# A change to a kernel

A Trainium2 kernel in Tile for eight cores. Each change is traced through the code before it is run; then its result is given, and at the end why.

## The inputs

From the reference program:

~~~python
kernel_name = 'mk_macaron_d1_jaxref_r4_05bff1'
~~~

The reference program's inputs, by name, type and shape, before any split over the cores:

~~~text
L0_attn_x: bfloat16 [2, 2048, 256]
L0_attn_Wp: bfloat16 [256, 40]
L0_attn_bp: bfloat16 [40]
L0_attn_Wv: bfloat16 [256, 256]
L0_attn_Wo: bfloat16 [256, 256]
L0_ffn_attn_nw: bfloat16 [256]
L0_ffn_attn_nb: bfloat16 [256]
L0_ffn_wg: bfloat16 [256, 8]
L0_ffn_inter_w: bfloat16 [8, 256, 1024]
L0_ffn_inter_b: bfloat16 [8, 1024]
L0_ffn_output_w: bfloat16 [8, 1024, 256]
L0_ffn_output_b: bfloat16 [8, 256]
L0_ffn_res_inter_w: bfloat16 [256, 1024]
L0_ffn_res_inter_b: bfloat16 [1024]
L0_ffn_res_output_w: bfloat16 [1024, 256]
L0_ffn_res_output_b: bfloat16 [256]
L0_ffn_res_coef: bfloat16 [256, 2]
~~~

## The kernel

This version passes the check below. Parts that the changes do not touch are left out, as marked.

~~~python
import concourse.bass as bass
import concourse.tile as tile
from concourse import mybir
from concourse.replica_groups import get_cc_xor_peer_info
F32 = mybir.dt.float32
F16 = mybir.dt.float16
BF16 = mybir.dt.bfloat16
I32 = mybir.dt.int32
U32 = mybir.dt.uint32
ALU = mybir.AluOpType
ACT = mybir.ActivationFunctionType
AX = mybir.AxisListType
# ... lines 13 to 22 left out
class Kernel:
    def __init__(self, tc, ins, outs):
        self.tc, self.nc, self.ins, self.out = tc, tc.nc, ins, outs[0]
    def constants(self, cp):
# ... lines 27 to 33 left out
        def column(lo, n, name, eng):
            src = ins[name][:] if len(ins[name].shape) == 1 else ins[name][0, :]
            eng.dma_start(out=self.colb[:, lo:lo + n], in_=src.rearrange("(k p) -> p k", p=128))
# ... lines 37 to 50 left out
        def load_late(lo, hi):
            for t, src in late_loads[lo:hi]:
# ... lines 53 to 67 left out
        self.wo = load("wo", [128, 2, 256], ins["L0_attn_Wo"].rearrange("(k p) n -> p k n", p=128), late=True)
        ones = cp.tile([128, 128], F32, name="ones")
        nc.gpsimd.memset(ones[:], 1.0)
        def tile(name, shape, dt=F32, fill=None):
            t = cp.tile(shape, dt, name=name)
            if fill is not None:
                nc.gpsimd.memset(t[:], fill)
            return t
# ... lines 76 to 79 left out
        def ramp(ap, step, n, base=0, mult=0):
            nc.gpsimd.iota(ap, pattern=[[step, n]], base=base, channel_multiplier=mult, allow_small_or_imprecise_dtypes=True)
        self.fill = cp.tile([128, 512], BF16, name="fill")
        nc.vector.memset(self.fill[:], 0.5)
        self.idb = select("idb", BF16, ALU.is_equal)
# ... lines 85 to 92 left out
        self.id16 = select("id16", F16, ALU.is_equal)
# ... lines 94 to 105 left out
        self.gh = tile("gh", [128, 2, 10], F16)
        self.gl = tile("gl", [128, 2, 10], F16)
# ... lines 108 to 115 left out
        def setup_gate(ps):
            def step0():
                nc.gpsimd.tensor_copy(bcol[:], self.colb[:, 2:4].unsqueeze(2).to_broadcast([128, 2, 128]))
            def step1():
                nc.vector.tensor_tensor(out=gw[:], in0=self.wgc[:], in1=self.colb[:, 0:2].unsqueeze(2).to_broadcast([128, 2, 10]), op=ALU.mult)
            def step2():
                nc.vector.tensor_copy(self.g0h[:], gw[:])
            def step3():
                nc.vector.tensor_tensor(out=self.g0l[:], in0=gw[:], in1=self.g0h[:], op=ALU.subtract)
            def step4():
                self.pm = ps.tile([128, 2, 10], F32, name="pm", tag="po", bufs=2)
                for t, g in enumerate((self.g0h, self.g0l)):
# ... lines 128 to 136 left out
        def centre_gate():
            nc.vector.scalar_tensor_tensor(out=gc[:], in0=self.csum[:].unsqueeze(1).to_broadcast([128, 2, 10]), scalar=-1.0 / 256.0, in1=gw[:],
                                           op0=ALU.mult, op1=ALU.add)
            nc.vector.tensor_copy(self.gh[:], gc[:])
            nc.vector.tensor_tensor(out=self.gl[:], in0=gc[:], in1=self.gh[:], op=ALU.subtract)
# ... lines 142 to 148 left out
        def constants_late():
# ... lines 150 to 153 left out
            ramp(self.row[0:32, 129:130], 0, 1, mult=128)
            ramp(self.nrow[:, 129:130], 0, 1, mult=-128)
            ramp(io32[:], 1, 32)
            ramp(jcol[:], 0, 1, mult=1)
# ... lines 158 to 181 left out
        def setup_wcol(ps):
            pw = ps.tile([128, 128], F16, name="pw", tag="sm")
            nc.tensor.transpose(pw[:], wf[:].rearrange("p a f -> p (a f)"), self.id16[:])
            nc.vector.tensor_copy(self.wcol[:], pw[:, 0:1])
        self.setup_wcol = setup_wcol
    def stat_tiles(self, sp):
        self.st = sp.tile([128, 4, 6], F32, name="st")
        self.mv = sp.tile([128, 4, 2], F32, name="mv")
        self.sq = sp.tile([128, 2, 4], F32, name="sq")
        self.rs = sp.tile([128, 2, 4], F32, name="rs")
        self.nms = sp.tile([128, 4], F32, name="nms")
# ... lines 193 to 195 left out
    def ag(self, i):
        self.nc.vector.bn_aggr(out=self.mv[:, i, :], in_=self.st[:, i, :])
    def eps(self, lo, hi, e):
        nc = self.nc
        nc.vector.tensor_scalar(out=self.sq[:, e, lo:hi], in0=self.mv[:, lo:hi, 1], scalar1=self.epsr[:, e:e + 1], scalar2=None, op0=ALU.add)
    def pow(self, lo, hi, e):
        self.nc.gpsimd.tensor_tensor(out=self.rs[:, e, lo:hi], in0=self.sq[:, e, lo:hi], in1=self.half[:, lo:hi], op=ALU.pow)
    def neg_mean(self, lo, hi, e):
        self.nc.vector.scalar_tensor_tensor(out=self.nms[:, lo:hi], in0=self.mv[:, lo:hi, 0], scalar=-1.0, in1=self.rs[:, e, lo:hi],
                                            op0=ALU.mult, op1=ALU.mult)
    def spin(self, n, cols=512):
        spun = self.pool.tile([128, 512], F32, name="spun", tag="ph", bufs=3)
        for _ in range(n):
            self.nc.tensor.matmul(spun[:, 0:cols], lhsT=self.fill[:, 0:128], rhs=self.fill[:, 0:cols], start=True, stop=True)
    def load_table(self, func):
        self.nc.scalar.activation(out=self.dum[:, 1:2], in_=self.dum[:, 0:1], func=func)
    def normed(self, z16, xt, i, e):
        self.nc.scalar.activation(out=z16[:, i, :], in_=xt[:, i, :], func=ACT.Identity, scale=self.rs[:, e, i:i + 1], bias=self.nms[:, i:i + 1])
    def send_z(self, cc, n, z16, i):
        zv = self.zall[n][:, :].rearrange("(b r i p) c -> b i p r c", b=2, r=8, p=128)
        return cc.remote_dma_broadcast_einops(zv[i // 2, i % 2], z16[:, i, :], remote_sem=self.sems[3 * n], repeat="R p c -> S p R c", exact_deps=True)
    def route(self, sp, cc, n, lg, lo, hi):
        nc = self.nc
        if lo == 0:
# ... lines 220 to 224 left out
        t, T = slice(lo, hi), hi - lo
        lgs, oh = self.lgs[:, t, :], self.oh[:, t, :]
        rs_all = self.rs[:, 1, t].unsqueeze(2).to_broadcast([128, T, 10])
        if n == 0:
            nc.vector.tensor_tensor(out=lgs, in0=lg[:], in1=rs_all, op=ALU.mult)
        else:
            nc.vector.tensor_tensor(out=lgs, in0=lg[:], in1=self.lx[:, t, :], op=ALU.add)
            nc.vector.tensor_tensor(out=lgs, in0=lgs, in1=rs_all, op=ALU.mult)
        shift = self.gt[:] if n == 0 else self.bw[:].unsqueeze(1).to_broadcast([128, T, 10])
        nc.vector.tensor_tensor(out=lgs, in0=lgs, in1=shift, op=ALU.add)
        nc.vector.tensor_reduce(out=self.mx[:, t, 0], in_=lgs[:, :, 0:8], axis=AX.X, op=ALU.max)
        nc.vector.tensor_tensor(out=oh, in0=lgs[:, :, 0:8], in1=self.mx[:, t, 0:1].to_broadcast([128, T, 8]), op=ALU.is_equal)
        nc.vector.tensor_tensor(out=oh, in0=oh, in1=self.rev8[:].unsqueeze(1).to_broadcast([128, T, 8]), op=ALU.mult)
        nc.vector.tensor_reduce(out=self.vme[:, t], in_=oh, axis=AX.X, op=ALU.max)
        for b in range(lo // 2, hi // 2):
            self.inc_v += cc.remote_dma_broadcast_einops(self.vall[n][:, b, :, :], self.vme[:, 2 * b:2 * b + 2], remote_sem=self.sems[3 * n + 1],
                                                         repeat="R p f -> S p R f")
    def front(self, sp, pp, cc, xt):
        nc = self.nc
        z16 = sp.tile([128, 4, 256], F16, name="z16")
        xp = pp.tile([128, 2, 512], BF16, name="xp", tag="tr", bufs=2)
        for i in range(4):
            for k in range(2):
                nc.tensor.transpose(xp[:, k, i * 128:(i + 1) * 128], xt[:, i, k * 128:(k + 1) * 128], self.idb[:])
        xs = sp.tile([128, 2, 512], BF16, name="xs")
        def half(h):
            nc.scalar.activation(out=xs[:, :, h * 256:(h + 1) * 256], in_=xp[:, :, h * 256:(h + 1) * 256], func=ACT.Copy)
        gate = self.setup_gate(pp)
        bn, ag = self.bn, self.ag
        eps, nm, pw = lambda lo, hi: self.eps(lo, hi, 1), lambda lo, hi: self.neg_mean(lo, hi, 1), lambda lo, hi: self.pow(lo, hi, 1)
# ... lines 255 to 266 left out
        self.normed(z16, xt, 0, 1)
        self.inc_z = self.send_z(cc, 0, z16, 0)
# ... lines 269 to 278 left out
        self.normed(z16, xt, 1, 1)
        self.inc_z += self.send_z(cc, 0, z16, 1)
        lg = pp.tile([128, 4, 10], F32, name="lg", tag="sm")
        for i in range(4):
            for t, g in enumerate((self.g0h, self.g0l)):
                for k in range(2):
                    nc.tensor.matmul(lg[:, i, :], lhsT=xs[:, k, i * 128:(i + 1) * 128], rhs=g[:, k, :], start=t == 0 and k == 0, stop=t == 1 and k == 1)
# ... lines 286 to 289 left out
        for i in (2, 3):
            self.normed(z16, xt, i, 1)
        self.gt = sp.tile([128, 4, 10], F32, name="gt")
        nc.vector.tensor_tensor(out=self.gt[:], in0=self.csum[:].unsqueeze(1).to_broadcast([128, 4, 10]),
                                in1=self.nms[:].unsqueeze(2).to_broadcast([128, 4, 10]), op=ALU.mult)
        nc.vector.tensor_tensor(out=self.gt[:], in0=self.gt[:], in1=self.bw[:].unsqueeze(1).to_broadcast([128, 4, 10]), op=ALU.add)
        self.constants_route()
        return z16, lg
    def ffn(self, sp, pp, cc, n, xt, z16, lg, finish):
# ... lines 299 to 301 left out
        mv, rs, nms, cols = self.mv, self.rs, self.nms, self.cols
        self.route(sp, cc, n, lg, 0 if n == 0 else 2, 4)
# ... lines 304 to 306 left out
        for i in (2, 3):
            self.inc_z += self.send_z(cc, n, z16, i)
# ... lines 309 to 312 left out
        zt = [pp.tile([128, 512], F16, name="zt", tag="tr", bufs=2) for _ in range(2)]
        for i in range(4):
            for k in range(2):
                nc.tensor.transpose(zt[k][:, i * 128:(i + 1) * 128], z16[:, i, k * 128:(k + 1) * 128], self.id16[:])
            if n == 1 and i < 3:
                self.spin(1)
        at16 = sp.tile([128, 2, 512], F16, name="at16")
        def affine(dst, src, k, eng):
            if eng is nc.scalar:
                nc.scalar.activation(out=dst, in_=src, func=ACT.Identity, scale=cols[:, k:k + 1], bias=cols[:, 2 + k:3 + k])
            else:
                nc.vector.tensor_scalar(out=dst, in0=src, scalar1=cols[:, k:k + 1], scalar2=cols[:, 2 + k:3 + k], op0=ALU.mult, op1=ALU.add)
        self.spin(3 if n == 0 else 4)
# ... lines 326 to 332 left out
        def res1(m):
            ph = pp.tile([128, 512], F32, name="ph", bufs=3)
            for k in range(2):
                nc.tensor.matmul(ph[:], lhsT=self.rw1[:, k, m * 128:(m + 1) * 128], rhs=at16[:, k, :], start=k == 0, stop=k == 1)
            nc.scalar.activation(out=hr[:, m, :], in_=ph[:], func=ACT.Gelu_apprx_tanh, bias=cols[:, 12 + m:13 + m])
        pos = []
        def res2(h):
            pos.append(pp.tile([128, 2, 256], F32, name="pr", tag="tr", bufs=2))
# ... lines 341 to 345 left out
        vt = pp.tile([32, 128], F32, name="vt", tag="sm")
# ... lines 347 to 350 left out
        nc.vector.tensor_tensor_scan(out=cum[:], data0=mt[:], data1=self.zero[:], initial=0.0, op0=ALU.add, op1=ALU.add)
        res1(0)
        if n == 1:
            self.spin(2)
        pb = pp.tile([32, 2], F32, name="pb", tag="sm")
# ... lines 356 to 359 left out
        nc.gpsimd.tensor_scalar(out=nrow[:, 0:128], in0=cum[:], scalar1=-1.0, scalar2=0.0, op0=ALU.mult, op1=ALU.add)
        nc.vector.tensor_copy(row[0:32, 0:128], cum[:])
        nc.vector.tensor_scalar(out=g1[0:32, :], in0=self.io16[:], scalar1=pb[:, 0:1], scalar2=None, op0=ALU.is_ge)
        nc.vector.tensor_scalar(out=row[0:32, 128:129], in0=pb[:, 0:1], scalar1=-1.0, scalar2=None, op0=ALU.mult)
# ... lines 364 to 370 left out
        for c in range(4):
            sel = pp.tile([128, 130], F32, name="sel", tag="tr" if c < 2 else "po", bufs=2)
# ... lines 373 to 377 left out
        for c, sel in enumerate(sels):
            nc.vector.tensor_scalar(out=junk[:], in0=sel[:, 0:128], scalar1=sel[:, 128:129], scalar2=None,
                                    op0=ALU.is_le, op1=ALU.add, accum_out=ct[:, c:c + 1])
            nc.vector.tensor_tensor(out=tok[:, c:c + 1], in0=sel[:, 129:130], in1=ct[:, c:c + 1], op=ALU.add)
# ... lines 382 to 400 left out
        pc = pp.tile([32, 8], F32, name="pc", tag="sm")
# ... lines 402 to 411 left out
        def load_part(h):
            t0, T = parts[h]
            for k in range(2):
                xt_ = pp.tile([128, 256], F16, name="xet", tag="tr", bufs=2)
                for u in range(T):
                    nc.tensor.transpose(xt_[:, u * 128:(u + 1) * 128], xe[:, t0 + u, k * 128:(k + 1) * 128], self.id16[:])
                affine(ae[:, k, t0 * 128:(t0 + T) * 128], xt_[:, 0:T * 128], k, nc.scalar if k == 0 and h == 0 else nc.vector)
        def first(h, m):
            t0, T = parts[h]
            t = slice(t0 * 128, (t0 + T) * 128)
            ph = pp.tile([128, 256], F32, name="pf", tag="ph", bufs=3)
            for k in range(2):
                nc.tensor.matmul(ph[:, 0:T * 128], lhsT=self.ew1[:, k, m * 128:(m + 1) * 128], rhs=ae[:, k, t], start=k == 0, stop=k == 1)
            nc.scalar.activation(out=he[:, m, t], in_=ph[:, 0:T * 128], func=ACT.Gelu_apprx_tanh, bias=cols[:, 4 + m:5 + m])
        yv = yall[:, :].rearrange("(r i p) c -> i p r c", i=4, p=128)
        inc_y = 0
        def send_y(h):
            t0, T = parts[h]
            inc = 0
            for u in range(T):
                c = t0 + u
                nc.vector.tensor_tensor(out=ye[:, c, :], in0=pse[h][:, u, :], in1=self.eb2[:], op=ALU.add)
# ... lines 434 to 436 left out
        def seconds(h, k):
            t0, T = parts[h]
            if k == 0:
                pse[h] = pp.tile([128, 2, 256], F32, name="po", bufs=2)
# ... lines 441 to 444 left out
        pl = pp.tile([128, 4, 8], F32, name="pl", tag="sm")
        def places(lo, hi):
            for i in range(lo, hi):
# ... lines 448 to 455 left out
        nc.vector.tensor_tensor(out=lsel[:], in0=pl[:], in1=oho[:], op=ALU.mult)
        loc = sp.tile([128, 4], F32, name="loc")
        nc.vector.tensor_reduce(out=loc[:], in_=lsel[:], axis=AX.X, op=ALU.add)
        sl = sp.tile([128, 4], F32, name="sl")
        nc.vector.tensor_scalar(out=sl[:], in0=vme[:], scalar1=-512.0, scalar2=4096.0, op0=ALU.mult, op1=ALU.add)
        slot = sp.tile([128, 4], U32, name="slot")
        nc.vector.scalar_tensor_tensor(out=slot[:], in0=loc[:], scalar=511.0, in1=sl[:], op0=ALU.min, op1=ALU.add)
        nc.vector.tensor_reduce(out=mx[:, :, 1], in_=lgs[:, :, 8:10], axis=AX.X, op=ALU.max)
        es = sp.tile([128, 4, 10], F32, name="es")
        nc.vector.tensor_tensor(out=es[:, :, 0:8], in0=lgs[:, :, 0:8], in1=mx8, op=ALU.subtract)
        nc.vector.tensor_tensor(out=es[:, :, 8:10], in0=lgs[:, :, 8:10], in1=mx[:, :, 1:2].to_broadcast([128, 4, 2]), op=ALU.subtract)
        bsc = sp.tile([128, 4, 2], F32, name="bsc")
        nc.vector.tensor_scalar(out=bsc[:, :, 0], in0=rs[:, 0, :], scalar1=0.5, scalar2=1.0, op0=ALU.mult, op1=ALU.add)
        nc.vector.scalar_tensor_tensor(out=bsc[:, :, 1], in0=mv[:, :, 0], scalar=-0.5, in1=rs[:, 0, :], op0=ALU.mult, op1=ALU.mult)
        base = sp.tile([128, 4, 256], F32, name="base")
        for i in range(4):
            nc.gpsimd.tensor_scalar(out=base[:, i, :], in0=xt[:, i, :], scalar1=bsc[:, i, 0:1], scalar2=bsc[:, i, 1:2], op0=ALU.mult, op1=ALU.add)
        for m in range(2, 27):
            if m in (5, 12):
                load_part(1 if m == 5 else 2)
            if m < 24:
                first(m // 8, m % 8)
            if m > 2:
                h, k = (m - 3) // 8, (m - 3) % 8
                seconds(h, k)
                if k == 7:
                    inc_y += send_y(h)
        nc.scalar.activation(out=es[:], in_=es[:], func=ACT.Exp)
        sm = sp.tile([128, 4, 2], F32, name="sms")
        nc.vector.tensor_reduce(out=sm[:, :, 0], in_=es[:, :, 0:8], axis=AX.X, op=ALU.add)
        nc.vector.tensor_reduce(out=sm[:, :, 1], in_=es[:, :, 8:10], axis=AX.X, op=ALU.add)
        nc.vector.reciprocal(sm[:], sm[:])
        hc0 = sp.tile([128, 4], F32, name="hc0")
        wm = sp.tile([128, 4], F32, name="wm")
        nc.vector.scalar_tensor_tensor(out=hc0[:], in0=es[:, :, 8], scalar=0.5, in1=sm[:, :, 1], op0=ALU.mult, op1=ALU.mult)
        nc.vector.scalar_tensor_tensor(out=wm[:], in0=es[:, :, 9], scalar=0.5, in1=sm[:, :, 1], op0=ALU.mult, op1=ALU.mult)
        nc.vector.tensor_tensor(out=wm[:], in0=wm[:], in1=sm[:, :, 0], op=ALU.mult)
        nc.vector.scalar_tensor_tensor(out=wm[:], in0=loc[:], scalar=512.0, in1=wm[:], op0=ALU.is_lt, op1=ALU.mult)
        for i in range(4):
            nc.vector.scalar_tensor_tensor(out=base[:, i, :], in0=self.rb2[:], scalar=hc0[:, i:i + 1], in1=base[:, i, :],
                                           op0=ALU.mult, op1=ALU.add)
        if n == 0:
            self.setup_lead(sp, pp)
        res2(0)
        if n == 0:
# ... lines 501 to 507 stand in the diff
            nc.gpsimd.indirect_dma_start(out=me[:, i, :], out_offset=None, in_=yall[:, :],
                                         in_offset=bass.IndirectOffsetOnAxis(ap=slot[:, i:i + 1], axis=0))
        for i in range(4):
            mine(i)
        for i in range(4):
            nc.vector.scalar_tensor_tensor(out=base[:, i, :], in0=pos[i // 2][:, i % 2, :], scalar=hc0[:, i:i + 1], in1=base[:, i, :],
                                           op0=ALU.mult, op1=ALU.add)
        finish(me, wm, base)
    def setup_lead(self, sp, pp):
        nc = self.nc
        pm = pp.tile([128, 512], F32, name="pm2", tag="ph", bufs=3)
        self.wvc = sp.tile([128, 2, 256], F16, name="wvc")
        self.wpc = sp.tile([128, 2, 40], F16, name="wpc")
        for w, o, wc, n in ((self.wp, 256, self.wpc, 40), (self.wv, 0, self.wvc, 256)):
            for k in range(2):
                nc.tensor.matmul(pm[:, o:o + n], lhsT=self.ones256b[:], rhs=w[:, k, :], start=k == 0, stop=k == 1)
        pms = sp.tile([128, 296], F32, name="pms")
# ... lines 525 to 530 stand in the diff
        for k in range(2):
# ... lines 532 to 537 stand in the diff
        pv = pp.tile([128, 512], F32, name="pv", tag="ph", bufs=3)
        pa = pp.tile([128, 40], F32, name="pa", tag="sm")[:] if apart else pv[:, 256:296]
        for k in range(2):
            nc.tensor.matmul(pa, lhsT=hts[:, k, :], rhs=self.wpc[:, k, :], start=k == 0, stop=k == 1)
        for k in range(2):
            nc.tensor.matmul(pv[:, 0:256], lhsT=hts[:, k, :], rhs=self.wvc[:, k, :], start=k == 0, stop=k == 1)
        return pv, pa
    def lead_values(self, pv, i, eng):
        nc, rs = self.nc, self.rs[:, 0, i:i + 1]
        out, src = self.snd[i // 2][:, :, i % 2, 0:32], pv[0][:, 0:256].rearrange("p (h d) -> p h d", h=8)
        if eng is nc.scalar:
            nc.scalar.activation(out=out, in_=src, func=ACT.Copy, scale=rs)
        else:
            nc.vector.tensor_scalar(out=out, in0=src, scalar1=rs, scalar2=None, op0=ALU.mult)
    def lead_paths(self, sp, pv, i):
        nc = self.nc
        lin = sp.tile([128, 40], F32, name="lin", bufs=2)
        nc.vector.scalar_tensor_tensor(out=lin[:], in0=pv[1], scalar=self.rs[:, 0, i:i + 1], in1=self.bp[:], op0=ALU.mult, op1=ALU.add)
        nc.scalar.activation(out=self.snd[i // 2][:, :, i % 2, 33:38], in_=lin[:].rearrange("p (h d) -> p h d", h=8), func=ACT.Tanh, scale=0.5)
    def exchange_heads(self, cc, b):
        part = self.rcv[:, 16 * b:16 * b + 16, :]
        s = self.sems[(6, 12)[b]]
        inc = cc.remote_dma_broadcast_einops(part.rearrange("p (r i) f -> p r (i f)", r=8), self.snd[b][:].rearrange("p s i f -> p s (i f)"),
                                             remote_sem=s, rearrange="R P S F -> S P R F")
        cc.wait_inc(s, inc, acquire=[part])
    def exchange_back(self, cc, b):
        s = self.sems[(7, 13)[b]]
        inc = cc.remote_dma_broadcast_einops(self.cr[b][:].rearrange("p r i d -> p r (i d)"),
                                             self.cs[:, 16 * b:16 * b + 16, :].rearrange("p (s i) d -> p s (i d)", s=8),
                                             remote_sem=s, rearrange="R P S F -> S P R F")
        cc.wait_inc(s, inc, acquire=[self.cr[b][:]])
    def turned_heads(self, sp, i, name):
        cta = sp.tile([128, 2, 4, 32], F16, name=name, bufs=2)
        self.nc.vector.tensor_copy(cta[:], self.cr[i // 2][:, :, i % 2, :].rearrange("p (k r) d -> p k r d", k=2))
        return cta
    def attend(self, sp, pp, ppool, cc):
        nc, kf, kt, qt, rcv, cs = self.nc, self.kf, self.kt, self.qt, self.rcv, self.cs
        offs = [0, 512, 1024, 896]
        def features(eng, lo, n):
            t = slice(lo, lo + n)
            for d in range(5):
                w = 1 << d
                eng.tensor_tensor(out=kf[:, t, w:2 * w], in0=kf[:, t, 0:w],
                                  in1=rcv[:, t, 33 + d:34 + d].to_broadcast([128, n, w]), op=ALU.mult)
        def flip(t0, n, pk):
            for x in range(n):
                nc.tensor.transpose(pk[0:32, x, :], kf[:, t0 + x, :], self.id16[:])
        def take(t0, n, pk, x=0):
            nc.vector.tensor_copy(qt[0:32, t0:t0 + n, :], pk[0:32, x:x + n, :])
        def keys(t0, n, eng):
            eng.tensor_scalar(out=kt[0:32, t0:t0 + n, :], in0=qt[0:32, t0:t0 + n, :], scalar1=self.wcol[0:32, :], scalar2=0.0, op0=ALU.mult, op1=ALU.add)
        def bounded(step):
            if step == 0:
                self.okc = sp.tile([128, 2], F32, name="okc")
                nc.vector.tensor_reduce(out=self.okc[:, 0:1], in_=rcv[:, :, 33:38], axis=AX.XY, op=ALU.max, apply_absolute_value=True)
                self.okh = sp.tile([128, 1], F16, name="okh")
                nc.vector.tensor_scalar(out=self.okh[:], in0=self.okc[:, 0:1], scalar1=1.0, scalar2=None, op0=ALU.is_le)
            elif step == 1:
                t = pp.tile([1, 1], F32, name="tp")
                nc.tensor.matmul(t[:], lhsT=self.okh[:], rhs=self.ones16[:], start=True, stop=True)
                self.okn = sp.tile([1, 1], I32, name="okn")
                nc.vector.tensor_copy(self.okn[:], t[:])
            else:
                self.bounded = nc.values_load(self.okn[:], engines=self.branching, min_val=0, max_val=128)
        chunks = []
        for nb, (b, Q) in enumerate(self.order):
            chunks += [(nb, "a"), (nb, "b")] + [(nb, c) for c in range(0, 4 * Q, 2)]
        state, psum = {}, {}
        avs = pp.tile([128, 2, 4, 64], F32, name="av", bufs=1)
        def score(n):
# ... lines 608 to 611 left out
            def mm(dst, j, lo):
                nc.tensor.matmul(dst, lhsT=kt[:, j, :], rhs=qall[:, lo:512], start=True, stop=True)
            s = psum[n] = pp.tile([128, 2, 512], F32, name="s", bufs=3)
# ... lines 615 to 618 left out
            elif c == "b":
                mm(s[:, 0, 0:256], q0 + 2, 256)
            else:
                for u in range(2):
                    mm(s[:, u, :], 16 * b + c + u, 0)
        def exponent(n):
            nb, c = chunks[n]
            if nb not in state:
                state[nb] = (ppool.tile([128, 12, 512], F16, name="full"), ppool.tile([128, 1280], F16, name="diag"))
            full, diag = state[nb]
            s = psum.pop(n)
            if c == "a":
                nc.scalar.activation(out=diag[:, 0:1024], in_=s[:].rearrange("p a q -> p (a q)"), func=ACT.Exp)
                for t in (0, 1, 3):
                    nc.vector.tensor_tensor(out=diag[:, offs[t]:offs[t] + 128], in0=diag[:, offs[t]:offs[t] + 128], in1=self.causal[:], op=ALU.mult)
            elif c == "b":
                nc.scalar.activation(out=diag[:, 1024:1280], in_=s[:, 0, 0:256], func=ACT.Exp)
                nc.vector.tensor_tensor(out=diag[:, 1024:1152], in0=diag[:, 1024:1152], in1=self.causal[:], op=ALU.mult)
            else:
                nc.scalar.activation(out=full[:, c:c + 2, :], in_=s[:], func=ACT.Exp)
        def values(n):
            nb, c = chunks[n]
            b, Q = self.order[nb]
            full, diag = state[nb]
            first = n == 0 or chunks[n - 1][0] != nb
            final = n == len(chunks) - 1 or chunks[n + 1][0] != nb
            todo = []
            if c == "a" or c == "b":
                for t in ((0, 1, 3) if c == "a" else (2,)):
                    for i in range(t, 4):
                        o = offs[t] + (i - t) * 128
                        todo.append((i, diag[:, o:o + 128], 4 * Q + t))
            else:
                todo = [(i, full[:, c + u, i * 128:(i + 1) * 128], c + u) for u in range(2) for i in range(4)]
            av = avs[:, nb % 2]
            for x, (i, lhs, jj) in enumerate(todo):
                nc.tensor.matmul(av[:, i, 0:33], lhsT=lhs, rhs=rcv[:, 16 * b + jj, 0:33], start=first and x == 0,
                                 stop=final and x == len(todo) - 1, skip_group_check=True)
            if final:
                q0 = 16 * b + 4 * Q
                rc = ppool.tile([128, 4, 1], F32, name="rc")
# ... lines 660 to 739 stand in the diff
            take(t0, 4, pk)
            keys(t0, 4, eng)
        flipped(12, nc.vector)
        flipped(0, nc.vector, "s")
        score(0)
        score(1)
        steps = {0: lambda: flipped(4, nc.vector), 1: lambda: flipped(8, nc.vector)}
# ... lines 747 to 761 stand in the diff
                score(n + 2)
            else:
                spun = pp.tile([128, 256], F32, name="tp")
                for _ in range(4):
                    nc.tensor.matmul(spun[:], lhsT=self.fill[:, 0:128], rhs=self.fill[:, 0:256], start=True, stop=True)
            if n in (0, 1):
                steps[n]()
            if n > 1:
                values(n - 2)
            if n > 1 and n in steps:
                steps[n]()
            if n > 1 and chunks[n - 2][0] == 3 and chunks[n - 1][0] == 4:
                with self.tc.If(self.bounded < 128):
                    self.attend_shifted(sp, pp, 0)
                self.exchange_back(cc, 0)
        values(N - 2)
        values(N - 1)
    def attend_shifted(self, sp, pp, b):
        nc, tc, kt, qt, rcv, cs = self.nc, self.tc, self.kt, self.qt, self.rcv, self.cs
        at = sp.tile([128, 2048], F32, name="at")
        nc.gpsimd.iota(at[:], pattern=[[1, 2048]], base=0, channel_multiplier=0, allow_small_or_imprecise_dtypes=True)
        last = sp.tile([128, 16], F32, name="last")
        nc.gpsimd.iota(last[:], pattern=[[128, 16]], base=0, channel_multiplier=1, allow_small_or_imprecise_dtypes=True)
        low = sp.tile([128, 2048], F32, name="low")
        top = sp.tile([128, 2], F32, name="top")
        row = sp.tile([128, 16, 128], F16, name="prow")
        turned = sp.tile([128, 16, 128], F16, name="pturn")
        with tc.For_i(0, 16) as j:
            nc.vector.tensor_scalar(out=low[:], in0=at[:], scalar1=last[:, bass.ds(j, 1)], scalar2=-3e38, op0=ALU.is_gt, op1=ALU.mult)
            for x in range(8):
                t = pp.tile([128, 256], F32, name="tp")
                nc.tensor.matmul(t[:], lhsT=qt[:, bass.ds(j + 16 * b, 1), :].rearrange("f o t -> f (o t)"),
                                 rhs=kt[:, 16 * b + 2 * x:16 * b + 2 * x + 2, :].rearrange("f o t -> f (o t)"), start=True, stop=True)
                part = low[:, x * 256:(x + 1) * 256]
                nc.vector.tensor_tensor(out=part, in0=t[:], in1=part, op=ALU.add)
            nc.vector.tensor_reduce(out=top[:, 0:1], in_=low[:], axis=AX.X, op=ALU.max)
            nc.vector.tensor_scalar(out=top[:, 1:2], in0=top[:, 0:1], scalar1=-1.0, scalar2=None, op0=ALU.mult)
            nc.scalar.activation(out=row[:].rearrange("p a k -> p (a k)"), in_=low[:], func=ACT.Exp, bias=top[:, 1:2])
            for g in range(4):
                t = pp.tile([128, 4, 128], F16, name="tp")
                for x in range(4):
                    nc.tensor.transpose(t[:, x, :], row[:, 4 * g + x, :], self.id16[:])
                nc.vector.tensor_copy(turned[:, 4 * g:4 * g + 4, :], t[:])
            av = pp.tile([128, 33], F32, name="tp")
# ... lines 806 to 808 left out
            nc.vector.tensor_scalar(out=cs[:, bass.ds(j + 16 * b, 1), :].rearrange("p o f -> p (o f)"), in0=av[:, 0:32], scalar1=top[:, 1:2],
                                    scalar2=None, op0=ALU.mult)
    def gate_products(self, out, cts):
        for t, g in enumerate((self.wgh, self.wgl)):
            for k in range(2):
                self.nc.tensor.matmul(out, lhsT=cts[:, k, :], rhs=g[:, k, :], start=t == 0 and k == 0, stop=t == 1 and k == 1)
    def merge(self, sp, pp, cc, xo):
        nc, z16 = self.nc, self.z16
        self.exchange_back(cc, 1)
        lg = pp.tile([128, 2, 10], F32, name="lg", tag="sm")
        ctss, sums = {}, {}
        for i in (2, 3):
            sums[i] = pp.tile([128, 256], F32, name="pq", tag="po", bufs=2)
            for k, part in enumerate((self.h16, self.l16)):
                nc.tensor.matmul(sums[i][:], lhsT=self.id16[:], rhs=part[:, i, :], start=k == 0, stop=False)
        self.spin(4)
        ctas = {i: self.turned_heads(sp, i, "cta") for i in (2, 3)}
        for i in (2, 3):
            pt = pp.tile([128, 2, 128], F16, name="pt", tag="tr", bufs=2)
            for k in range(2):
                nc.tensor.transpose(pt[:, k, :], ctas[i][:, k, :, :].rearrange("p r d -> p (r d)"), self.id16[:])
            ctss[i] = sp.tile([128, 2, 128], F16, name="cts", bufs=4)
            if i == 2:
                nc.scalar.activation(out=ctss[i][:], in_=pt[:], func=ACT.Copy)
            else:
                nc.vector.tensor_copy(ctss[i][:], pt[:])
        for i in (2, 3):
            for k in range(2):
                nc.tensor.matmul(sums[i][:], lhsT=ctss[i][:, k, :], rhs=self.wo[:, k, :], start=False, stop=k == 1)
            nc.vector.bn_stats(out=self.st[:, i, :], in_=sums[i][:])
        for i in (2, 3):
            self.ag(i)
            self.gate_products(lg[:, i - 2, :], ctss[i])
        self.eps(2, 4, 1)
        self.pow(2, 4, 1)
        self.neg_mean(2, 4, 1)
        for i in (2, 3):
            nc.scalar.activation(out=z16[:, i, :], in_=sums[i][:], func=ACT.Identity, scale=self.rs[:, 1, i:i + 1], bias=self.nms[:, i:i + 1])
        def keep():
            for i in (2, 3):
                nc.vector.tensor_copy(xo[:, i, :], sums[i][:])
        self.spin(4)
        return z16, lg, keep
    def to_rank_0(self, cc, every, part):
        for arm in self.tc.SwitchCoreId([mybir.EngineType.Pool], n=128):
            r = arm.logical % 8
            for i in part:
                s = self.sems[8 + i]
                if r:
                    to = get_cc_xor_peer_info(arm.logical, r)
                    cc.remote_dma(every[:, r, i, :], every[:, 0, i, :], remote_sem=s, pid=to.peer_pid, routing_id=to.peer_routing_id,
                                  dma_engine_mask=to.peer_dma_mask)
                else:
                    inc = sum(get_cc_xor_peer_info(arm.logical ^ x, x).peer_dma_mask.bit_count() for x in range(1, 8))
                    cc.wait_inc(s, inc, acquire=[every[:, 1:8, i, :]])
    def run(self):
        nc, tc = self.nc, self.tc
        eng = mybir.EngineType
        order = dict(engines={eng.PE, eng.Activation, eng.DVE, eng.Pool})
        self.order = [(0, 3), (0, 0), (0, 2), (0, 1), (1, 0), (1, 3), (1, 1), (1, 2)]
        with tc.sbuf_pool(name="cp", bufs=1) as cp, tc.sbuf_pool(name="sp", bufs=1) as sp:
            self.zall = [nc.dram_tensor("zall%d" % n, [4096, 256], F16) for n in range(2)]
            self.yall = [nc.dram_tensor("yall%d" % n, [4096, 256], F16) for n in range(2)]
            self.vall = [cp.tile([128, 2, 8, 2], F32, name="vall%d" % n) for n in range(2)]
            self.snd = [cp.tile([128, 8, 2, 38], F16, name="snd%d" % b) for b in range(2)]
            self.rcv = cp.tile([128, 32, 38], F16, name="rcv")
            self.cs = cp.tile([128, 32, 32], F16, name="cs")
            self.cr = [cp.tile([128, 8, 2, 32], F16, name="cr%d" % b) for b in range(2)]
            self.kf = cp.tile([128, 32, 32], F16, name="kf")
            self.kt = cp.tile([128, 32, 128], F16, name="kt")
            self.qt = cp.tile([128, 32, 128], F16, name="qt")
# ... lines 880 to 886 stand in the diff
            self.h16 = cp.tile([128, 4, 256], F16, name="h16")
            self.l16 = cp.tile([128, 4, 256], F16, name="l16")
            shared = [a[:, :] for a in self.zall + self.yall] + [v[:] for v in self.vall]
            shared += [self.rcv[:], every[:]] + [c[:] for c in self.cr]
            with tc.collective(replica_groups=GROUPS, shared_outs=shared, sems=14) as cc:
                self.sems = cc.sems
                with tc.psum_pool(name="psf0", bufs=1, reuse_waits="tile") as pp, tc.manual_schedule(**order):
                    self.stat_tiles(sp)
                    self.pool = pp
                    self.constants(cp)
                    nc.vector.memset(self.dum[:], 0.0)
                    self.load_table(ACT.Gelu_apprx_tanh)
                    z16, lg = self.front(sp, pp, cc, self.xbf)
                    def finish0(me, wm, base):
                        def total(i):
                            nc.vector.scalar_tensor_tensor(out=x1[:, i, :], in0=me[:, i, :], scalar=wm[:, i:i + 1], in1=base[:, i, :],
                                                           op0=ALU.mult, op1=ALU.add)
                        bn, ag = lambda i: self.bn(x1, i), self.ag
                        def root(lo, hi):
                            self.eps(lo, hi, 0)
                            self.pow(lo, hi, 0)
                        def half(i):
                            nc.scalar.activation(out=self.h16[:, i, :], in_=x1[:, i, :], func=ACT.Copy)
                        turn = lambda i: self.lead_turn(sp, pp, i)
                        product = lambda t: self.lead_product(pp, t)
                        values = lambda pv, i: self.lead_values(pv, i, nc.scalar)
                        paths = lambda pv, i: self.lead_paths(sp, pv, i)
                        total(0)
                        half(0)
                        bn(0)
                        t0 = turn(0)
                        p0 = product(t0)
                        total(1)
                        half(1)
                        ag(0)
                        bn(1)
                        t1 = turn(1)
                        p1 = product(t1)
                        ag(1)
                        root(0, 2)
                        total(2)
# ... lines 928 to 939 left out
                        nc.gpsimd.tensor_copy(self.h16[:, 3, :], x1[:, 3, :])
# ... lines 941 to 949 left out
                    self.ffn(sp, pp, cc, 0, self.xbf, z16, lg, finish0)
                    self.exchange_heads(cc, 1)
                with tc.psum_pool(name="psa", bufs=1, reuse_waits="tile") as pp, tc.sbuf_pool(name="pp", bufs=2) as ppool, tc.manual_schedule(**order):
                    self.branching = mybir.ALL_ENGINES
                    self.attend(sp, pp, ppool, cc)
                    with tc.If(self.bounded < 128):
                        self.attend_shifted(sp, pp, 1)
                    self.load_table(ACT.Gelu_apprx_tanh)
                with tc.psum_pool(name="psf1", bufs=1, reuse_waits="tile") as pp, tc.manual_schedule(**order):
                    self.pool = pp
                    z16, lg, self.keep = self.merge(sp, pp, cc, x2)
                    o = self.out.rearrange("b (r i p) d -> b i p r d", r=8, p=128)
                    def finish1(me, wm, base):
                        for part in ((0, 1, 2, 3),):
                            for i in part:
                                nc.vector.scalar_tensor_tensor(out=every[:, 0, i, :], in0=me[:, i, :], scalar=wm[:, i:i + 1], in1=base[:, i, :],
                                                               op0=ALU.mult, op1=ALU.add)
                            self.to_rank_0(cc, every, part)
# ... lines 968 to 972 left out
                    self.ffn(sp, pp, cc, 1, x2, z16, lg, finish1)
def kernel(tc, ins, outs):
    Kernel(tc, ins, outs).run()
~~~

## The check

Each version is built for the chip and then run in the instruction-level simulator with its race detector on. The run must end, and the outputs must be finite and agree with the reference within bounds. A version can fail by a data race, a semaphore race, a deadlock, NaN or inf, wrong values, a read of memory that it has not written, or a refusal by the build. The simulator fills memory that was never written with NaN and refuses most reads of bytes that still belong to an earlier tile. Tile gives a tile its slot at its first write; tiles of one tag take their slots in the order in which the code first writes them, while other ready work may be reordered; a deadlock over slots is found when the kernel is built. The race detector takes semaphore waits and drains, with what follows from them, as order. Queue order serves between TensorE's matmuls and transposes, except in the row-tile case below; on another engine it does not order a compute instruction's write after an earlier compute instruction's read, whatever the distance. It also counts as data races, when nothing orders them, two engines on one PSUM bank and 32-partition quadrant, reads included; two matmuls from different row tiles of one tiling mode into one bank and quadrant; and two Pool instructions in which different Q7 cores both read or both write the same 16 partitions, the cores being counted from each operand's start partition. A wait on an engine's compute instruction covers its earlier compute instructions. Most reads of SBUF or PSUM bytes last written under another tensor's name are refused, padding included.

## Change 1, to the kernel above

~~~diff
--- before.py
+++ after.py
@@ -501,7 +501,8 @@
             self.setup_wcol(pp)
         res2(1)
         if n == 0:
-            self.spin(8)
+            self.project_gate(sp, pp)
+            self.spin(4)
         cc.wait_inc(s_y, inc_y, acquire=[yall[:, :]])
         me = sp.tile([128, 4, 256], F16, name="me")
         def mine(i):
@@ -525,6 +526,22 @@
         nc.scalar.activation(out=pms[:], in_=pm[:, 0:296], func=ACT.Copy)
         for w, o, wc, n in ((self.wp, 256, self.wpc, 40), (self.wv, 0, self.wvc, 256)):
             nc.gpsimd.tensor_tensor(out=wc[:], in0=w[:], in1=pms[:, o:o + n].unsqueeze(1).to_broadcast([128, 2, n]), op=ALU.subtract)
+    def project_gate(self, sp, pp):
+        nc = self.nc
+        t = pp.tile([128, 2, 256], BF16, name="wt", tag="ph", bufs=3)
+        for j in range(2):
+            for k in range(2):
+                nc.tensor.transpose(t[:, k, j * 128:(j + 1) * 128], self.wo[:, j, k * 128:(k + 1) * 128], self.idb[:])
+        wot = sp.tile([128, 2, 256], BF16, name="wot")
+        nc.scalar.activation(out=wot[:], in_=t[:], func=ACT.Copy)
+        self.spin(2)
+        t = pp.tile([128, 2, 10], F32, name="wg", tag="sm")
+        for j in range(2):
+            for m, g in enumerate((self.gh, self.gl)):
+                for k in range(2):
+                    nc.tensor.matmul(t[:, j, :], lhsT=wot[:, k, j * 128:(j + 1) * 128], rhs=g[:, k, :], start=m == 0 and k == 0, stop=m == 1 and k == 1)
+        nc.vector.tensor_copy(self.wgh[:], t[:])
+        nc.vector.tensor_tensor(out=self.wgl[:], in0=t[:], in1=self.wgh[:], op=ALU.subtract)
     def lead_turn(self, sp, pp, i):
         nc = self.nc
         ht = pp.tile([128, 2, 128], F16, name="ht", tag="tr", bufs=2)
@@ -532,6 +549,7 @@
             nc.tensor.transpose(ht[:, k, :], self.h16[:, i, k * 128:(k + 1) * 128], self.id16[:])
         hts = sp.tile([128, 2, 128], F16, name="hts", bufs=4)
         nc.scalar.activation(out=hts[:], in_=ht[:], func=ACT.Copy)
+        self.hts[i] = hts
         return hts
     def lead_product(self, pp, hts, apart=False):
         nc = self.nc
@@ -660,80 +678,59 @@
                 nc.vector.reciprocal(rc[:], av[:, :, 32:33])
                 nc.vector.tensor_tensor(out=cs[:, q0:q0 + 4, :], in0=av[:, :, 0:32], in1=rc[:].to_broadcast([128, 4, 32]), op=ALU.mult)
         def x_logits(step):
-            if step < 4:
-                part = (self.h16, self.l16)[step // 2]
+            if step < 2:
                 t = pp.tile([128, 2, 256], F16, name="tp")
                 for u in range(2):
-                    i = 2 * (step % 2) + u
                     for k in range(2):
-                        nc.tensor.transpose(t[:, k, u * 128:(u + 1) * 128], part[:, i, k * 128:(k + 1) * 128], self.id16[:])
-                if step % 2 == 0:
-                    self.xs2[step // 2] = sp.tile([128, 2, 512], F16, name="xs2%d" % (step // 2))
-                lo = 256 * (step % 2)
-                nc.vector.tensor_copy(self.xs2[step // 2][:, :, lo:lo + 256], t[:])
-            elif step < 6:
-                t = pp.tile([128, 2, 10], F32, name="tp")
-                terms = [(self.xs2[0], self.gh), (self.xs2[0], self.gl), (self.xs2[1], self.gh)]
-                for u in range(2):
-                    i = 2 * (step - 4) + u
-                    for m, (x, g) in enumerate(terms):
-                        for k in range(2):
-                            nc.tensor.matmul(t[:, u, :], lhsT=x[:, k, i * 128:(i + 1) * 128], rhs=g[:, k, :],
-                                             start=m == 0 and k == 0, stop=m == 2 and k == 1)
-                nc.vector.tensor_copy(self.lx[:, 2 * (step - 4):2 * (step - 4) + 2, :], t[:])
-            elif step == 6:
-                t = pp.tile([128, 2, 256], BF16, name="tp")
-                for j in range(2):
-                    for k in range(2):
-                        nc.tensor.transpose(t[:, k, j * 128:(j + 1) * 128], self.wo[:, j, k * 128:(k + 1) * 128], self.idb[:])
-                self.wot = sp.tile([128, 2, 256], BF16, name="wot")
-                nc.vector.tensor_copy(self.wot[:], t[:])
+                        nc.tensor.transpose(t[:, k, u * 128:(u + 1) * 128], self.l16[:, 2 * step + u, k * 128:(k + 1) * 128], self.id16[:])
+                if step == 0:
+                    self.xl = sp.tile([128, 2, 512], F16, name="xl")
+                nc.vector.tensor_copy(self.xl[:, :, 256 * step:256 * step + 256], t[:])
             else:
                 t = pp.tile([128, 2, 10], F32, name="tp")
-                for j in range(2):
-                    for m, g in enumerate((self.gh, self.gl)):
+                for u in range(2):
+                    i = 2 * (step - 2) + u
+                    high, low = self.hts[i], self.xl[:, :, i * 128:(i + 1) * 128]
+                    for m, (x, g) in enumerate(((high, self.gh), (high, self.gl), (low, self.gh))):
                         for k in range(2):
-                            nc.tensor.matmul(t[:, j, :], lhsT=self.wot[:, k, j * 128:(j + 1) * 128], rhs=g[:, k, :],
-                                             start=m == 0 and k == 0, stop=m == 1 and k == 1)
-                nc.vector.tensor_copy(self.wgh[:], t[:])
-                nc.vector.tensor_tensor(out=self.wgl[:], in0=t[:], in1=self.wgh[:], op=ALU.subtract)
+                            nc.tensor.matmul(t[:, u, :], lhsT=x[:, k, :], rhs=g[:, k, :], start=m == 0 and k == 0, stop=m == 2 and k == 1)
+                nc.vector.tensor_copy(self.lx[:, 2 * (step - 2):2 * (step - 2) + 2, :], t[:])
         own = {}
         def merge_0(step):
-            i = step % 2
-            if step < 2:
-                if step == 0:
-                    self.z16 = sp.tile([128, 4, 256], F16, name="z16")
-                cta = self.turned_heads(sp, i, "cta")
-                t = pp.tile([128, 2, 128], F16, name="tp")
-                for k in range(2):
-                    nc.tensor.transpose(t[:, k, :], cta[:, k, :, :].rearrange("p r d -> p (r d)"), self.id16[:])
-                own[i] = sp.tile([128, 2, 128], F16, name="cts", bufs=4)
-                nc.vector.tensor_copy(own[i][:], t[:])
-            elif step < 4:
+            if step == 0:
+                self.z16 = sp.tile([128, 4, 256], F16, name="z16")
+                t = pp.tile([128, 2, 2, 128], F16, name="tp")
+                for i in range(2):
+                    cta = self.turned_heads(sp, i, "cta")
+                    for k in range(2):
+                        nc.tensor.transpose(t[:, i, k, :], cta[:, k, :, :].rearrange("p r d -> p (r d)"), self.id16[:])
+                own["t"] = sp.tile([128, 2, 2, 128], F16, name="ctt")
+                nc.vector.tensor_copy(own["t"][:], t[:])
+            elif step < 3:
+                i = step - 1
                 t = pp.tile([128, 256], F32, name="tp")
                 for k, part in enumerate((self.h16, self.l16)):
                     nc.tensor.matmul(t[:], lhsT=self.id16[:], rhs=part[:, i, :], start=k == 0, stop=False)
                 for k in range(2):
-                    nc.tensor.matmul(t[:], lhsT=own[i][:, k, :], rhs=self.wo[:, k, :], start=False, stop=k == 1)
+                    nc.tensor.matmul(t[:], lhsT=own["t"][:, i, k, :], rhs=self.wo[:, k, :], start=False, stop=k == 1)
                 nc.vector.tensor_copy(self.x2[:, i, :], t[:])
                 self.bn(self.x2, i)
                 self.ag(i)
                 self.eps(i, i + 1, 1)
                 self.pow(i, i + 1, 1)
-            elif step < 6:
-                self.neg_mean(i, i + 1, 1)
-                nc.vector.tensor_scalar(out=self.z16[:, i, :], in0=self.x2[:, i, :], scalar1=self.rs[:, 1, i:i + 1], scalar2=self.nms[:, i:i + 1],
-                                        op0=ALU.mult, op1=ALU.add)
+                nc.gpsimd.tensor_tensor(out=self.nms[:, i:i + 1], in0=self.mv[:, i:i + 1, 0], in1=self.rs[:, 1, i:i + 1], op=ALU.mult)
+            elif step < 5:
+                i = step - 3
+                nc.gpsimd.tensor_scalar(out=self.z16[:, i, :], in0=self.x2[:, i, :], scalar1=self.rs[:, 1, i:i + 1], scalar2=self.nms[:, i:i + 1],
+                                        op0=ALU.mult, op1=ALU.subtract)
                 inc = self.send_z(cc, 1, self.z16, i)
                 self.inc_z = inc if i == 0 else self.inc_z + inc
-            elif step == 6:
+            elif step == 5:
                 own["lg"] = pp.tile([128, 2, 10], F32, name="tp")
                 for u in range(2):
-                    self.gate_products(own["lg"][:, u, :], own[u])
+                    self.gate_products(own["lg"][:, u, :], own["t"][:, u, :, :])
             else:
                 self.route(sp, cc, 1, own["lg"], 0, 2)
-        features(nc.vector, 12, 4)
-        features(nc.gpsimd, 0, 12)
         def flipped(t0, eng, tag="tp"):
             pk = pp.tile([128, 4, 128], F16, name="tp") if tag == "tp" else pp.tile([128, 4, 128], F16, name="pk", tag="s", bufs=3)
             flip(t0, 4, pk)
@@ -747,15 +744,15 @@
         features(nc.gpsimd, 16, 16)
         nc.gpsimd.tensor_tensor(out=self.l16[:], in0=self.x1[:], in1=self.h16[:], op=ALU.subtract)
         for x in range(4):
-            steps[(3, 5, 6, 7)[x]] = lambda x=x: flipped(16 + 4 * x, nc.gpsimd)
-        for x in range(8):
-            steps[(12, 13, 14, 15, 18, 19, 24, 25)[x]] = lambda x=x: x_logits(x)
+            steps[(3, 5, 7, 13)[x]] = lambda x=x: flipped(16 + 4 * x, nc.gpsimd)
+        for x in range(4):
+            steps[(12, 14, 19, 24)[x]] = lambda x=x: x_logits(x)
         N = len(chunks)
         steps[8] = lambda: bounded(0)
-        steps[10] = lambda: bounded(1)
-        steps[17] = lambda: bounded(2)
-        for x in range(8):
-            steps[26 + x] = lambda x=x: merge_0(x)
+        steps[15] = lambda: bounded(1)
+        steps[18] = lambda: bounded(2)
+        for x in range(7):
+            steps[(26, 27, 29, 30, 31, 32, 36)[x]] = lambda x=x: merge_0(x)
         for n in range(N):
             exponent(n)
             if n + 2 < N:
@@ -880,7 +877,7 @@
             self.lx = cp.tile([128, 4, 10], F32, name="lx")
             self.wgh = cp.tile([128, 2, 10], F16, name="wgh")
             self.wgl = cp.tile([128, 2, 10], F16, name="wgl")
-            self.xs2 = {}
+            self.hts = {}
             every = cp.tile([128, 8, 4, 256], BF16, name="every")
             x1 = self.x1 = cp.tile([128, 4, 256], F32, name="x1")
             x2 = self.x2 = cp.tile([128, 4, 256], F32, name="x2")
~~~

### Trace

1. The diff, in order.
 - Hunk 1: in `ffn`, for n == 0, `self.spin(8)` becomes `self.project_gate(sp, pp)` and `self.spin(4)`.
 - Hunk 2: the new `project_gate` takes a PSUM tile of tag "ph" and one of tag "sm", an SBUF tile `wot`, and writes `wgh` and `wgl`.
 - Hunk 3: `lead_turn` stores `self.hts[i] = hts`.
 - Hunk 4: `x_logits` shrinks to four steps and reads `hts` and a new `xl`. `merge_0` shrinks to seven steps, with a new `ctt`, and moves `nms` and `z16` to Pool. The lines `features(nc.vector, 12, 4)` and `features(nc.gpsimd, 0, 12)` go.
 - Hunk 5: the step numbers of `flipped`, `x_logits`, `bounded` and `merge_0` change.
 - Hunk 6: `self.xs2 = {}` becomes `self.hts = {}`.

2. Hunks 1 and 2: do the operands of `project_gate` fit? `wt` is [128, 2, 256] BF16, 1024 bytes, inside one 2 KiB bank. The four transposes take `self.wo[:, j, k*128:...]` with `idb` (BF16), as the removed step 6 did. ScalarE copies it to `wot`, which is legal. `wg` is [128, 2, 10] F32, 80 bytes. For each j, the first matmul (m=0, k=0) starts and the fourth stops, and group j=0 is finished before j=1 starts. By the Trainium skill's PSUM page a start clears only has_written bits and not data, so the finished j=0 columns survive j=1's start. VectorE reads `t` once per instruction as its one PSUM tensor, and `wgh` is SBUF. This closes.

3. Are `gh` and `gl` ready at that place? `centre_gate` writes both from `gc`. Its call is in left-out lines. The printed `constants` defines it, and `setup_gate` for the front stage; Tile tracks the dependency on the named tiles, so `gh` and `gl` are ready if the left-out call comes before `project_gate`. The tag order is also plain: "ph" has three slots, and `wt` is read by one activation before `spin` takes another. "sm" users follow each other with their reads issued. No cycle shows.

4. Hunk 3: does `hts[i]` live until `attend`? It has `bufs=4`, four tiles are made (i = 0 to 3), and `sp` stays open through `run`. The tile holds the transposed `h16[:, i]`, exactly what `xs2[0]` held. `lx[:, i]` then sums high·gh + high·gl + low·gh, the same terms. `xl` is filled at steps 0 and 1, columns 0:256 and 256:512. Step 2 reads i = 0, 1 and step 3 reads i = 2, 3. All are written first.

5. Hunk 4, `merge_0`: is the sign of `nms` consistent? Pool writes `nms = mean * rs`, now positive, and z is `x2 * rs - nms`, which equals the old value. `route` with n = 1 reads `lx`, `rs` and `bw`, not `nms`; `merge` rewrites `nms[2:4]` through `neg_mean`. The operands of both Pool instructions are SBUF tiles, so the ban on PSUM for GpSimd is kept. `ctt` is 512 columns of F16, copied from a 1024-byte PSUM tile. `own["lg"]` is held in "tp" from step 32 to step 36. Between them no other step takes "tp": the last is `merge_0(4)` at 31, and `spun` starts only at n = 38. Closed.

6. Hunk 5: the number of chunks is 8·2 + 2·(0+2+4+6) = 40, so step 36 exists. Chunk 20 is the first of batch 1. It is scored in trip n = 18, and the last `flipped(28)` runs at 13. `bounded(2)` at 18 precedes the If at n = 21, where `chunks[19]` is nb 3 and `chunks[20]` is nb 4. The keys 3, 5, 7, 8, 12, 13, 14, 15, 18, 19, 24 do not collide. Closed.

7. The removed lines at the end of hunk 4: who now writes `kf` for tiles 0 to 15? `features` writes `kf[:, t, w:2*w]` for w = 1, 2, 4, 8, 16, hence columns 1 to 31 from column 0 and `rcv[:, t, 33 + d]`. Before, one call covered tiles 12 to 15 on VectorE and one covered 0 to 11 on Pool. Could a plus line put them elsewhere? The hunk header says 80 old lines and 59 new ones. The context and plus lines from `nc.vector.reciprocal` to `flip(t0, 4, pk)` count to 59 with no `features` call among them. Hunk 5 begins at old line 747 with `features(nc.gpsimd, 16, 16)`, and the old lines 740 to 746 are printed: `take`, `keys`, `flipped(12, nc.vector)`, `flipped(0, nc.vector, "s")`, the two scores and `steps`. None calls `features`.

8. First trip after the change: `flipped(12, nc.vector)` runs `flip(12, 4, pk)`, whose transposes read `kf[:, 12, :]` to `kf[:, 15, :]`, all 32 columns. Then `flipped(0, ...)` reads tiles 0 to 3, and steps 0 and 1 read tiles 4 to 11. The only `features` call left covers 16 to 31. `kf` is made by a plain `cp.tile([128, 32, 32], F16, name="kf")` with no fill there. The product chain needs column 0 set by a left-out line, and nothing printed writes columns 1 to 31 of tiles 0 to 15.

9. Could a left-out line fill the whole of `kf`? If it set every column to a constant, the read would be of written bytes, but the keys of batch 0 would then lose the path values in `rcv`, and the softmax would be wrong. Either way the attention of batch 0 cannot come out right, whatever the schedule. The doubling chain itself asks only for column 0, so the unwritten read is the nearer reading of the printed code.

10. Weighing: the `project_gate` and `merge_0` rewrites close on what is printed. The loss of both `features` calls does not, and it is met on every schedule at the first transposes of `attend`. The forecast is a read by TensorE of columns of `kf` that were never written; wrong values come second, should the left-out lines fill `kf` whole.

Verdict before the run: it reads memory that it has not written, or goes out of bounds (chance of passing: 4 in 100).

### Result

The version produced NaN or inf.

~~~text
concourse.bass_interp.WorkerFailure: Worker process crashed during simulation: 1 (exit code 1), 2 (exit code 1), 3 (exit code 1), 4 (exit code 1), 5 (exit code 1), 8 (exit code 1)
Worker 1 raised bass_rust.NonfiniteError: tp_864 has 15872 nan elements, 96.875%
(The other workers' errors are in this exception's `raised`, and on stderr.)
~~~

## Trying a fix

Steps 7 and 8 found it. `tp_864` fits the "tp" tile of `flipped(12, nc.vector)`: 32 × 4 × 128 = 16384 elements, whose 31 rows from unwritten `kf` columns 1 to 31 give 15872 NaN, 96.875%. The two removed `features` calls must return before `flipped`.

~~~diff
--- before.py
+++ after.py
@@ -732,4 +732,6 @@
             else:
                 self.route(sp, cc, 1, own["lg"], 0, 2)
+        features(nc.vector, 12, 4)
+        features(nc.gpsimd, 0, 12)
         def flipped(t0, eng, tag="tp"):
             pk = pp.tile([128, 4, 128], F16, name="tp") if tag == "tp" else pp.tile([128, 4, 128], F16, name="pk", tag="s", bufs=3)
~~~

The two calls cover tiles 12 to 15 and 0 to 11, and the kept call covers 16 to 31, so every transpose reads written columns. They take no new tile. What remains is a fault that the NaN hid: the new step numbers, the single "tp" slot held from 32 to 36, the Pool form of `nms`, or `project_gate`. Steps 2 to 6 found these closed, so a pass is likely, though left-out lines leave some doubt. Chance of passing: 87 in 100.

The patched version passed the check.

The pass confirms that the two calls were the whole fault: the new step numbers, the Pool form of `nms` and `project_gate` hold together in this check, though no run tested any of them alone, and the patched version was not run on a chip. The patch cures the fault: `kf` is computed from `rcv` again. It adds no wait that the version before the change lacked and gives up no part of the rewrite; no other printed place needs mending.

## Why change 1 failed

The rule that decides the case is the check's own: memory that was never written holds NaN. The missing writer comes from the code, where a transpose carries each NaN of its input into PSUM. Before the change the same two `features` calls, placed ahead of `flipped`, protected these flips.

On a chip the kernel would be harmed too (not run): the code never computes these features, so batch 0 attends with whatever bytes `kf` held.

The trace in hindsight. Steps 7 and 8 decided it, and they hold. The message shows the fault as NaN carried into a PSUM tile, not as a refused read.

The share of NaN settles the doubt in step 9: `kf` was not filled whole, and column 0 was set. The patched version then passed with the rest of the change in place.

Step 5 is false in "the last is `merge_0(4)` at 31": that step only runs the Pool `tensor_scalar` and `send_z`, and the last taker of "tp" before 32 is `merge_0(2)` at 29. Its conclusion stands.

Steps 3 and 4 rested on left-out lines: the `centre_gate` call, and the turns for i = 2 and 3.

To carry over. When a change rewrites a block and deletes calls at its edge, list every buffer range those calls wrote and find, for each later read of it, a remaining writer, as with the tiles of `kf` that `flip` transposes here.
